# A change to a kernel

A Trainium2 kernel in raw Bass. Each change is traced through the code before it is run; then its result is given, and at the end why.

## The inputs

The reference program's inputs, by name, type and shape:

~~~text
x: float32 [8, 256, 256]
cond_64: float32 [8, 64]
fside_16xSxS_0: float32 [16, 256, 256]
mask_BxS_bk0: bool [8, 256]
L0_cond_wt: float32 [8, 256]
L0_cond_wg: float32 [8, 64]
L0_cond_w_gate: float32 [8, 256, 128]
L0_cond_w_up: float32 [8, 256, 128]
L0_cond_w_down: float32 [8, 128, 256]
L0_cond_sw_gate: float32 [256, 256]
L0_cond_sw_up: float32 [256, 256]
L0_cond_sw_down: float32 [256, 256]
L0_ffn_Wg: float32 [256, 8]
L0_ffn_bg: float32 [8]
L0_ffn_W1: float32 [8, 256, 512]
L0_ffn_b1: float32 [8, 512]
L0_ffn_W2: float32 [8, 512, 256]
L0_ffn_b2: float32 [8, 256]
L1_cond_g_in: float32 [256]
L1_cond_null_attn_bias: float32 [16]
L1_cond_Wq: float32 [256, 1024]
L1_cond_Wkv: float32 [256, 128]
L1_cond_Wo: float32 [1024, 256]
L1_cond_g_out: float32 [256]
L1_ffn_gate_w: float32 [16, 256]
L1_ffn_expert_bias: float32 [16]
L1_ffn_w1: float32 [16, 128, 256]
L1_ffn_b1: float32 [16, 128]
L1_ffn_w2: float32 [16, 256, 128]
L1_ffn_b2: float32 [16, 256]
L1_ffn_w3: float32 [16, 128, 256]
L1_ffn_b3: float32 [16, 128]
L1_ffn_sw1: float32 [256, 256]
L1_ffn_sb1: float32 [256]
L1_ffn_sw2: float32 [256, 256]
L1_ffn_sb2: float32 [256]
L1_ffn_sw3: float32 [256, 256]
L1_ffn_sb3: float32 [256]
~~~

## The kernel

This version passes the check below. Parts that the changes do not touch are left out, as marked.

~~~python
from contextlib import ExitStack
import concourse.bass as bass
from concourse import mybir
F32 = mybir.dt.float32
F16 = mybir.dt.float16
I32 = mybir.dt.int32
U32 = mybir.dt.uint32
U8 = mybir.dt.uint8
ALU = mybir.AluOpType
ACT = mybir.ActivationFunctionType
AX_X = mybir.AxisListType.X
P = 128
BATCH, SEQ, DIM = 8, 256, 256
# ... lines 14 to 16 left out
PAIRS = 2 * TOKENS
# ... lines 18 to 22 left out
HEADS, DH = 16, 64
# ... lines 24 to 33 left out
NPAIR = HEADS // 2
# ... lines 35 to 65 left out
class Ring:
    def __init__(self, sem, name, depth=RING, part_of=None):
        self.sems = part_of.sems[:depth] if part_of else [sem(f"{name}{r}") for r in range(depth)]
        self.count = part_of.count if part_of else [0] * depth
class RingOf(Ring):
    def __init__(self, *parts):
        self.sems = [s for ring, a, z in parts for s in ring.sems[a:z]]
        self.count = [n for ring, a, z in parts for n in ring.count[a:z]]
class Again(Ring):
    def __init__(self, *parts):
        self.sems, self.count = [s for s, n in parts], [n for s, n in parts]
class Use:
    def __init__(self, ring, tiles, dmas=1):
        self.sems, self.dmas = ring.sems, dmas
        self.before = list(ring.count)
        depth = len(ring.sems)
        for r in range(depth):
            ring.count[r] += 16 * dmas * len(range(r, tiles, depth))
        self.after = list(ring.count)
# ... lines 85 to 143 left out
class Attention:
    def __init__(self, sem, loads):
# ... lines 146 to 174 left out
        self.blocks_stored = None
        self.blocks_loaded = None
# ... lines 177 to 183 left out
def build(nc, io):
    ctx = ExitStack()
    with ctx:
# ... lines 187 to 213 left out
        c_wo = c_wo.rearrange("p (j n) -> p j n", j=NPAIR)
# ... lines 215 to 352 left out
        ffn_y = [b[:, 0:DIM] for b in (psY, psM)]
        rows_x = psX[:, :].rearrange("p (k i n) -> p k i n", k=KD, i=QT)
        keys_values_x = psX[:, 0:SEQ]
        values_x = psX[:, SEQ:SEQ + QT * DH].rearrange("p (i n) -> p i n", i=QT)
        y0_dram = nc.dram_tensor("y0_scratch", [TOKENS, DIM], F32, kind="Internal").ap()
        d_in = nc.dram_tensor("d_rows", [16 * TOKENS, ZROW], F32, kind="Internal").ap()
        blocks_dram = nc.dram_tensor("c_blocks", [4, 4, P, PIECE], F32, kind="Internal").ap()
        def by_tile(dram):
            return dram.rearrange("(t p) d -> t p d", p=P)
        def dram_tile(dram, t):
            return by_tile(dram)[bass.ds(t, 1), :, :].rearrange("o p d -> (o p) d")
        consts_made = sem("consts_made")
        first_loaded = sem("first_loaded")
        consts_loaded = sem("consts_loaded")
        x_loaded = sem("x_loaded")
        logitsT_done, logitsT_ready = sem("logitsT_done"), sem("logitsT_ready")
        def done_dmas(use, s0, off):
            each, depth = 16 * use.dmas, len(use.sems)
            return (each // depth) * s0 + each * (off // depth + 1) + use.before[off % depth]
        def wait_dma(eng, use, s0, off):
            eng.wait_ge(use.sems[off % len(use.sems)], done_dmas(use, s0, off))
        def wait_slot_free(eng, use, s0, off):
            wait(eng, use.sems[off % RING], done_dmas(use, s0, off) - 16 * use.dmas)
        def wait_dmas(eng, use):
            for s, n in zip(use.sems, use.after):
                eng.wait_ge(s, n)
        slots_stored, results_moved, tokens_stored = (Ring(sem, n) for n in ("slots_stored", "results_moved", "tokens_stored"))
        rows_gathered_deep = Ring(sem, "rows_gathered", ROWS_DEEP)
        rows_gathered = Ring(sem, "rows_gathered", ROWS, part_of=rows_gathered_deep)
        w1_loaded = Ring(sem, "w1_loaded")
        x_chunk = Use(slots_stored, RING)
        def slot_rows(f, off):
            ring = d_rows if f.name == "df" else rows
            return ring[:, off % len(f.loaded.sems), 0:DIM]
        def rows_landed(f, s0, off):
            return f.loaded.sems[off % len(f.loaded.sems)], done_dmas(f.loaded, s0, off)
        def stage(name, experts, src, loads, eps):
            s = Stage(sem, name, experts, src, 16 * loads, eps)
            s.pair_dram = nc.dram_tensor(f"{name}_pairs", [PAIRS + s.NT * P, DIM], F32, kind="Internal").ap() if name != "a" else None
            s.slot_dram = nc.dram_tensor(f"{name}_slots", [s.NT * P, DIM], F32, kind="Internal").ap() if name == "a" else None
            s.slots_stored = {"a": lambda: Use(slots_stored, (s.NT + 1) // PAIR), "b": lambda: Use(results_moved, s.NT), "d": lambda: None}[name]()
            s.gathered = Use(results_moved, TT, dmas=2) if name == "a" else None
            s.all_routed = 3 if name == "b" else 2
            s.experts = (s.routed, 1) if name == "d" else (s.experts_known, 4)
            s.token_stored = Use(tokens_stored, TT) if name == "b" else None
            return s
        def ffn(name, n, hw, hk, kind, st, w_in, w_out, b_in, b_out):
            f = Ffn(sem, name, n, hw, hk, kind, st, w_in, w_out, b_in, b_out)
            f.loaded = Use(rows_gathered_deep if kind == "leaky" else rows_gathered, n) if kind != "silu" else None
            f.outs = n if kind == "gelu" else (n + 1) // PAIR
            f.h_read = f.h_pre if kind == "gelu" else f.h_ready
            return f
        A = stage("a", 8, io["x"], 4, 1e-20)
        B = stage("b", 8, y0_dram, 3, 1e-9)
        D = stage("d", 16, None, 20, 1e-10)
        fA = ffn("af", A.NT, 256, 1, "leaky", st=A,
                 w_in=lambda j, k, t: a_wr[:, t % (DEEP * PAIR), k * 2 * P + j * P:k * 2 * P + (j + 1) * P],
                 w_out=lambda j, e: one(a_down, e), b_in=None, b_out=None)
        fB = ffn("bf", B.NT, 512, 4, "gelu", st=B,
                 w_in=lambda j, k, r: b_w1[:, r, (k * 4 + j) * P:(k * 4 + j + 1) * P],
                 w_out=lambda j, e: b_w2[:, bass.ds(e, 1), j, :].rearrange("p o n -> p (o n)"),
                 b_in=lambda e: one(b_b1, e).unsqueeze(2).to_broadcast([P, 4, P]), b_out=lambda e: one(b_b2, e))
        fD = ffn("df", D.NT, 256, 1, "silu", st=D,
                 w_in=lambda j, k, t: d_wr[:, t % (DEEP * PAIR), k * 2 * P + j * P:k * 2 * P + (j + 1) * P],
                 w_out=lambda j, e: one(d_w2, e), b_in=lambda j, e: d_b13[:, j, bass.ds(e, 1)], b_out=lambda e: one(d_b2, e))
        a_xT = a_xT.rearrange("p (k t) -> p k t", k=KD)
        def a_x_of(k, q):
            return a_xT[:, k, q * QUAD * P:(q + 1) * QUAD * P]
        def d_x_of(k, q):
            both = acc[:, QUAD * q:QUAD * q + QUAD, :].rearrange("p t n -> p (t n)")
            return both.rearrange("p (b k n) -> p b k n", b=QUAD // QT, k=KD)[:, :, k, :]
        A.rt, B.rt = rt_a, rt_b
        A.shared = Shared(sem, "as", A.tokT_ready, QUAD, a_x_of, a_hT.rearrange("p (r c t) -> p r c t", r=2, c=CHUNKS),
                          a_parts.rearrange("p (r n t) -> p r n t", r=KEPT, n=2), a_sgu, a_sdown, None)
        B.shared = None
        D.shared = Shared(sem, "ds", D.tokT_ready, QUAD // QT, d_x_of, None, d_parts, d_s13, d_s2, d_sb13)
        B.token_ready, D.token_ready = A.combined, sem("d_token_ready")
        D.dispatched = Use(RingOf((rows_gathered_deep, ROWS, ROWS_DEEP)), 4 * BATCH)
        A.ffn, B.ffn, D.ffn = fA, fB, fD
        fA.tiles, fD.tiles = (lambda f: lambda p: range(PAIR * p, min(PAIR * p + PAIR, f.n)))(fA), (lambda f: lambda p: range(PAIR * p, min(PAIR * p + PAIR, f.n)))(fD)
# ... lines 433 to 438 stand in the diff
        class Experts:
            def __init__(self, eng, f, depth=RING):
                self.eng, self.f, self.depth = eng, f, depth
                self.registers = [eng.alloc_register(f"{f.name}_expert{r}") for r in range(depth)]
            def fetch(self, s0, o):
                if live(s0, o, self.f.n):
                    self.eng.reg_load(self.registers[o % self.depth], tile_expert[0:1, bass.ds(s0 + o, 1)])
            def of(self, o):
                return self.eng.snap(self.registers[o % self.depth], min_val=0, max_val=self.f.st.E - 1)
        def logits_of(st, a, z):
            bank, at = (psL, 0) if a < HALF else (psM, HALF)
            return bank[:, (a - at) * st.E:(z - at) * st.E]
        def pe_turn_tokens(pe, st, rows, t, banks, u):
            wait(pe, st.tokT_ready, t - len(banks) + 1)
            for k in range(KD):
                last = pe.transpose(banks[u % len(banks)][:, k, :], rows[:, k * P:(k + 1) * P], ident[:, :])
            last.then_inc(st.tok_turned, 1)
        def pe_warm(pe):
            pe.wait_ge(consts_made, 2)
            for _ in range(8):
                pe.matmul(psM[:, 0:P], ones_f[:, :], ones_f[:, :], start=True, stop=True)
        def pe_cond_logits(pe):
            pe.wait_ge(cond_step, 1)
            pe.matmul(psM[:, 0:64], ones_f[0:64, :], cg[:, :, :].rearrange("p b e -> p (b e)"), start=True, stop=True
                      ).then_inc(cond_step, 1)
        def pe_router_quads(pe, st, w):
            def turn_back(q):
                pe.wait_ge(logitsT_ready, q + 1)
                for t in range(QUAD * q, QUAD * q + QUAD):
                    at = (t % QUAD) * P
                    pe.transpose(logits_of(st, t, t + 1), logitsT[0:st.E, q % 2, at:at + P], ident[0:st.E, 0:st.E]
                                 ).then_inc(st.logits_done, 1)
            def direct(q):
                for t in range(QUAD * q, QUAD * q + QUAD):
                    pe.wait_ge(st.tokT_ready, t + 1)
                    for k in range(KD):
                        last = pe.matmul(logits_of(st, t, t + 1), a_xT[:, k, t * P:(t + 1) * P], w[:, k, :],
                                         start=(k == 0), stop=(k == KD - 1))
                    last.then_inc(st.logits_done, 1)
            quads = TT // QUAD
            for q in range(quads + 1):
                if q < quads:
                    pe.wait_ge(x_chunk.sems[q], 16)
                for t in range(QUAD * q, min(QUAD * q + QUAD, TT)):
                    pe_turn_tokens(pe, st, acc[:, t, :], t, quad_x, t)
                if q == 1:
                    pe.wait_ge(first_loaded, 16 * len(first))
                    pe_cond_logits(pe)
                if 1 <= q < quads:
                    pe.wait_ge(st.tokT_ready, QUAD * q)
                    for k in range(KD):
                        last = pe.matmul(psH[0:st.E, (q - 1) % 2, :], w[:, k, :],
                                         st.shared.x_of(k, q - 1), start=(k == 0), stop=(k == KD - 1))
                    last.then_inc(logitsT_done, 1)
                if q == quads:
                    pe.wait_ge(cond_step, 3)
                if q >= 2:
                    turn_back(q - 2)
                if q == quads:
                    direct(q - 1)
        def pe_router_turn(pe, st, t):
            pe.wait_ge(st.token_ready, t + 1)
            pe_turn_tokens(pe, st, xr[:, t % RING, :], t, router_x, t)
        def pe_router_logits(pe, st, w, t):
            pe.wait_ge(st.tokT_ready, t + 1)
            for k in range(KD):
                last = pe.matmul(logits_of(st, t, t + 1), xrT[:, t % 2, k, :], w[:, k, :],
                                 start=(k == 0), stop=(k == KD - 1))
            last.then_inc(st.logits_done, 1)
        def pe_keep_clock(pe, n):
            for _ in range(n):
                pe.transpose(psY[:, 0:P], ident[:, :], ident[:, :])
        def pe_counts(pe, st):
            n = TT * st.E
            pe.wait_ge(st.onehot_ready, 2)
            oh_et = oh16[:, 0:n].rearrange("p (t e) -> p e t", e=st.E)
            pe.matmul(psM[:, 0:n], before16[:, :], oh_et, start=True, stop=True)
            pe.matmul(psM[:, n:2 * n], ones16[:, :], oh_et, start=True, stop=True).then_inc(st.prefix_done, 1)
        def pe_expert_row(pe, st):
            pe.wait_ge(st.experts_known, 2)
# ... lines 519 to 650 left out
        def act_shared_rest_d(act, sh):
            act.wait_ge(D.routed, D.all_routed)
            act.wait_ge(sh.h_ready, UNITS)
            wait_dmas(act, D.slots_stored)
# ... lines 655 to 849 left out
        def ask_w1(eng, experts, f, s0, o):
            experts.fetch(s0, o)
            e = experts.of(o)
            eng.dma_start(b_w1[:, o % RING, :], io["b_w1"][bass.ds(e, 1), :, :].rearrange("o p n -> (o p) n")
                          ).then_inc(f.w1.sems[o % RING], 16)
# ... lines 855 to 882 left out
        def dve_ffn_b(dve, f):
            experts = Experts(dve, f)
            def body(s0, u):
# ... lines 886 to 892 left out
                if live(s0, u - 2, f.n):
# ... lines 894 to 896 left out
                    wait_slot_free(dve, f.st.slots_stored, s0, u - 2)
# ... lines 898 to 901 left out
        def dve_ffn_pairs(dve, f):
# ... lines 903 to 918 left out
            def results(p):
                n, stored = len(f.tiles(p)), f.st.slots_stored
# ... lines 921 to 1128 left out
                if st is B and t >= ROWS:
                    pool.wait_ge(f.turned, t - ROWS + 1)
                elif st is A and t >= ROWS_DEEP:
                    pool.wait_ge(f.turned, (t - ROWS_DEEP) // PAIR + 1)
                landed, _ = rows_landed(f, 0, t)
                pool.indirect_dma_start(out=slot_rows(f, t), out_offset=None, in_=st.src,
                                        in_offset=bass.IndirectOffsetOnAxis(ap=inv[:, t:t + 1], axis=0)).then_inc(landed, 16)
        def pool_scatter_rows(pool, st, t):
            if t == 0:
                pool.wait_ge(st.routed, 2)
            pool.wait_ge(st.ffn.y_out, t + 1)
            pool.indirect_dma_start(out=st.pair_dram, out_offset=bass.IndirectOffsetOnAxis(ap=home[:, t:t + 1], axis=0),
                                    in_=ys[:, t % RING, :], in_offset=None).then_inc(st.slots_stored.sems[t % RING], 16)
        def pool_scatter_results(pool, st):
            f = st.ffn
            for t in range(st.NT):
                if t % PAIR == 0:
                    pool.wait_ge(f.y_out, t // PAIR + 1)
                    pool.wait_ge(st.homed, 2 * (t // PAIR) + 2)
                pool.indirect_dma_start(out=st.pair_dram, out_offset=bass.IndirectOffsetOnAxis(ap=home[:, t:t + 1], axis=0),
                                        in_=d_ys[:, t % ROWS, :], in_offset=None).then_inc(st.slots_stored.sems[t % ROWS], 16)
        def sp_load_rows(sp, st):
            f = st.ffn
            sp.wait_ge(*st.experts)
            wait_dmas(sp, st.dispatched)
            at = [sp.alloc_register(f"{f.name}_start{r}") for r in range(RING)]
            for t in range(f.n):
                if t >= ROWS:
                    p = (t - ROWS) // PAIR
                    sp.wait_ge(f.turned, p + 1)
                    sp.wait_ge(st.homed, 2 * p + 2)
                sp.reg_load(at[t % RING], tile_start[0:1, t:t + 1])
                row = sp.snap(at[t % RING], min_val=0, max_val=16 * TOKENS - P)
                sp.dma_start(d_rows[:, t % ROWS, :], d_in[bass.ds(row, P), :]).then_inc(f.loaded.sems[t % ROWS], 16)
        def load_results(eng, st, tiles):
            for t in tiles:
                if t < TT - SUMMED:
                    eng.dma_start(pair_rows_d[:, t, :, :], pair_rows(st, t)).then_inc(st.gathered.sems[t], 16)
                else:
                    own = t - (TT - SUMMED)
                    eng.dma_start(sum_rows[:, own, :, :], pair_rows(st, t)).then_inc(st.summed.sems[own], 16)
        def sp_combine(sp, st):
            wait_dmas(sp, st.slots_stored)
            load_results(sp, st, range(0, TT - SUMMED))
            for t in range(TT):
                sp.wait_ge(st.combined, t + 1)
                sp.dma_start(dram_tile(io["out"], t), x2[:, t, :]).then_inc(out_stored.sems[t % RING], 16)
            wait_dmas(sp, out_stored)
        def pool_slots(pool, st, between=None):
            behind = ROWS + 3
            for t in range(ROWS, st.NT + behind):
                if t >= behind:
                    pool_scatter_rows(pool, st, t - behind)
                if t < st.NT:
                    pool_gather_rows(pool, st, t, t + 1)
                if between is not None:
                    between(pool, t)
        def pool_gather_results(pool, st):
            pool.wait_ge(st.routed, st.all_routed)
            wait_dmas(pool, st.slots_stored)
            for t in range(TT):
                if t >= RING:
                    pool.wait_ge(st.combined, t - RING + 1)
                for c in range(2):
                    pool.indirect_dma_start(out=gat[:, t % RING, c, :], out_offset=None, in_=st.slot_dram,
                                            in_offset=bass.IndirectOffsetOnAxis(ap=slot_u[:, c * TT + t:c * TT + t + 1], axis=0)
                                            ).then_inc(st.gathered.sems[t % RING], 16)
        def pair_rows(st, t):
            pairs = st.pair_dram[0:PAIRS, :].rearrange("(t p c) d -> t p c d" if st is D else "(c t p) d -> t p c d", c=2, p=P)
            return pairs[bass.ds(t, 1), :, :, :].rearrange("o p c d -> (o p) c d")
        def sp_store_slots(sp, st):
            f, tiles = st.ffn, by_tile(st.slot_dram).rearrange("t p d -> p t d")
            for p in range(f.outs):
                n, at = len(f.tiles(p)), PAIR * (p % 2)
                sp.wait_ge(f.y_out, p + 1)
                sp.dma_start(tiles[:, PAIR * p:PAIR * p + n, :], ys[:, at:at + n, :]).then_inc(st.slots_stored.sems[p % RING], 16)
        def sp_store_tokens(sp, st, store):
            def body(s0, u):
                sp.wait_ge(st.combined, s0 + u + 1)
                store(s0, u)
# ... lines 1209 to 1217 stand in the diff
                last = pe.matmul(psM[:, 0:DIM], nv2[:, 0:1].to_broadcast([P, P]), c_wo[:, j, :], start=(j == 0), stop=(j == NPAIR - 1))
            last.then_inc(C.null_mm, 1)
        def pe_queries(pe, k, j, odd, b):
            if j == 0:
                pe.wait_ge(C.xnT_ready, 2 * b + 2)
            wait(pe, C.qr_ready, k if k < 2 else k - k % 2)
            for c in range(KD):
                last = pe.matmul(psY[:, (k % 2) * SEQ:(k % 2 + 1) * SEQ], c_wq[:, c, j * P:(j + 1) * P], c_xnT[:, odd, c, :],
                                 start=(c == 0), stop=(c == KD - 1))
            last.then_inc(C.qr_mm, 1)
        def pe_scores(pe, p, j, b):
            pe.wait_ge(C.qr_ready, p + 1)
            if j == 0:
                pe.wait_ge(C.kvT_ready, 3 * b + 2)
            wait(pe, C.score_ready, 2 * (p - 1))
            for i, (a, z) in enumerate(((0, KEYS0), (KEYS0, KEYS))):
                for o in range(2):
                    half = slice(DH * o, DH * o + DH)
                    last = pe.matmul(psS[j % 2][:, o, a:z], c_qr[half, j % 2, i * P:(i + 1) * P], c_kT[half, i:i + z - a],
                                     start=True, stop=True)
            last.then_inc(C.s_mm, 1)
        def pe_sum(pe, p, j, b):
            wait_dma(pe, C.blocks_loaded, 0, p)
            if j == 0:
                pe.wait_ge(C.v_ready, b + 1)
            wait(pe, C.o_ready, p - p % 2)
            sums = psL[:, :].rearrange("p (i r a q) -> p i r a q", i=QT, r=2, q=32)[:, :, p % 2, :, :]
            weights = c_x2[p % 4][:, :, 0:2 * (QT + 1), :].rearrange("p a (o i) q -> p o i a q", o=2)
            for n, queries, blocks in ((0, slice(0, QT), slice(0, QT)), (1, slice(1, QT), slice(QT, QT + 1))):
                for o in range(2):
                    last = pe.matmul(sums[DH * o:DH * o + DH, queries, :, :],
                                     c_v[:, b % 2, n, :], weights[:, o, blocks, :, :], start=(n == 0), stop=(n == 1))
            last.then_inc(C.pv_mm, 1)
        def pe_out(pe, p, j, b):
            pe.wait_ge(C.o_ready, p + 1)
            if j == 0:
                wait(pe, C.out_raw, 2 * b)
            for i in range(QT):
                last = pe.matmul(psM[:, i * DIM:(i + 1) * DIM], c_oT[:, i, p % 2, :], c_wo[:, j, :],
                                 start=(j == 0 and i == 0), stop=(j == NPAIR - 1), skip_group_check=True)
            last.then_inc(C.wo_mm, 1)
        def pe_rows(pe, b):
            pe.wait_ge(C.xn_ready, 2 * b + 2)
            wait(pe, C.v_ready, b)
            if b >= 3:
                pe.wait_ge(D.tokT_ready, b - 2)
            for i in range(QT):
                for k in range(KD):
                    last = pe.transpose(rows_x[:, k, i, :], c_xn[:, i, k * P:(k + 1) * P], ident[:, :])
            last.then_inc(C.xn_turned, 1)
        def pe_kv(pe, b, odd):
            pe.wait_ge(C.xnT_ready, 2 * b + 2)
            for k in range(KD):
                last = pe.matmul(keys_values_x, c_wkv[:, k, :], c_xnT[:, odd, k, :],
                                 start=(k == 0), stop=(k == KD - 1))
            last.then_inc(C.kv_mm, 1)
        def pe_v_turn(pe, b):
            pe.wait_ge(C.kvT_ready, 3 * b + 3)
            for i in range(QT):
                last = pe.transpose(values_x[:, i, :], c_vT[DH:P, i * P:(i + 1) * P], ident[DH:P, DH:P])
            last.then_inc(C.v_turned, 1)
        def pe_z_turn(pe, b):
            if b == BATCH - 1:
                pe.wait_ge(D.psx_read, 2 * b - 1)
            elif b == BATCH - 2:
                pe.wait_ge(D.tokT_ready, b)
            else:
                pe.wait_ge(C.v_ready, b + 3)
            pe.wait_ge(D.token_ready, 4 * b + 2)
            for i in range(QT):
                for k in range(KD):
                    last = pe.transpose(rows_x[:, k, i, :], d_stage[:, b % 2, 0, i, k * P:(k + 1) * P], ident[:, :])
            last.then_inc(D.tok_turned, 1)
        def pe_z_logits(pe, b, bank):
            pe.wait_ge(D.tokT_ready, b + 1)
            zT = acc[:, QT * b:QT * b + QT, :].rearrange("p i n -> p (i n)").rearrange("p (k i n) -> p k i n", k=KD, i=QT)
            for i in range(QT):
                for k in range(KD):
                    last = pe.matmul(bank[:, 16 * i:16 * i + 16], zT[:, k, i, :], d_gw[:, k, :], start=(k == 0), stop=(k == KD - 1))
            last.then_inc(D.logits_done, 1)
# ... lines 1298 to 1340 left out
        def pe_batch(pe, b, odd, first, last):
            pairs = NPAIR * BATCH
            for k in range(NPAIR // 2):
                a = NPAIR * b + 2 * k
                x = a - LAG
                for p in (a + 2, a + 3):
                    if p < pairs:
                        pe_scores(pe, p, p % NPAIR, p // NPAIR)
                for s in (x, x + 1):
                    if s >= 0:
                        pe_sum(pe, s, s % NPAIR, s // NPAIR)
# ... lines 1352 to 1359 left out
                for p in (a + 4, a + 5):
                    if p < pairs:
                        pe_queries(pe, p, p % NPAIR, p // NPAIR % 2, p // NPAIR)
                if k == 2 and last:
                    pe.wait_ge(D.weights_loaded, D.loads)
                    pe.wait_ge(C.qr_ready, pairs)
# ... lines 1366 to 1368 left out
                for s in (x, x + 1):
                    if s >= 0:
                        pe_out(pe, s, s % NPAIR, s // NPAIR)
# ... lines 1372 to 1386 left out
        def pe_attention(pe):
# ... lines 1388 to 1399 left out
            first = NPAIR * (BATCH - 1)
            for j in range(NPAIR - LAG, NPAIR, 2):
                for i in (j, j + 1):
                    pe_sum(pe, first + i, i, BATCH - 1)
                if j == NPAIR - LAG:
# ... lines 1405 to 1455 left out
        def act_load_d(act, p):
            n = p - NPAIR - 12
# ... lines 1458 to 1481 left out
        def act_batch(act, b, odd, first, last):
            for j in range(NPAIR):
                p = 8 * b + j
                more = not (last and j == NPAIR - 1)
                if first and j == 5:
                    act_rowsT(act, b + 1, 1 - odd)
                if j % 2 == 0 and p + 2 < NPAIR * BATCH:
# ... lines 1489 to 1530 left out
        def dve_first_batch(dve):
            for i, landed in enumerate((first_pair.sems[0], C.pairs_loaded)):
                row = x2[:, i, :]
                dve.wait_ge(landed, first_pair.after[0] if i == 0 else 16)
# ... lines 1535 to 1574 left out
        def dve_blocks(dve, p, j, o):
            n = ORDER.index(o)
            dve.wait_ge(C.p_ready, 4 * p + 2 * n + 2)
            if p >= 4 and n == 0:
                wait_dma(dve, C.blocks_stored, 0, p - 4)
            nc.vector.transpose(out=c_x1[p % 4][:, :, (QT + 1) * o:(QT + 1) * (o + 1), :].rearrange("p b i q -> p i b q"),
                                in_=c_p[:, j % 2, o, 1:1 + BLOCK].rearrange("p (i b q) -> p i b q", b=4, q=32)).then_inc(C.blocks_turned, 1)
        def dve_o(dve, p):
            dve.wait_ge(C.pv_mm, p + 2)
            wait_dma(dve, C.blocks_loaded, 0, p)
            wait_dma(dve, C.blocks_loaded, 0, p + 1)
# ... lines 1586 to 1747 left out
        def dve_batch(dve, b, odd, first, last):
            for j in range(NPAIR):
                p = 8 * b + j
                more = not (last and j == NPAIR - 1)
# ... lines 1752 to 1777 left out
        def dve_attention(dve):
# ... lines 1779 to 1795 left out
            for j in range(NPAIR - LAG - 2, NPAIR, 2):
                dve_o(dve, NPAIR * (BATCH - 1) + j)
# ... lines 1798 to 1881 left out
        def pool_dispatch(pool, b, n):
# ... lines 1883 to 1888 left out
            pool.indirect_dma_start(out=d_in, out_offset=bass.IndirectOffsetOnAxis(ap=t_dest[:, b % 2, n:n + 1], axis=0),
                                    in_=d_stage[:, b % 2, c, i, :], in_offset=None).then_inc(D.dispatched.sems[n], 16)
        def pool_batch(pool, b, odd, first, last):
            for j in range(NPAIR):
                p = 8 * b + j
                over = (j + 2) // NPAIR
                for n, o in enumerate(ORDER):
                    early = j == 6 and b + 2 < BATCH
                    h = 2 * j + n - 12 if early else 2 * j + n if first else 2 * j + n + 2
                    due = early or (h <= 2 * QT and not last)
                    if due:
                        pool_pairs_wait(pool, b + 2 if early else b + 1, h)
                    if j == 4 and n == 0:
                        pool.wait_ge(C.xn_ready, 2 * b + 2)
                    if not (last and over):
                        pool_bm(pool, b + over, p + 2, (j + 2) % NPAIR, o)
                    if due:
                        pool_pairs(pool, b + 2 if early else b + 1, h)
                    if (j, n) == ((3, 0) if first else (2, 1)) and not last:
                        pool_row_rstd(pool, b + 1)
                    if j == 4 and n == 0:
                        pool_add_bias(pool, b)
                    if j in (4, 5) and b >= 3:
                        pool_dispatch(pool, b - 3, 2 * (j - 4) + n)
                    if j == 6 and n == 1 and last:
                        pool_stage_free(pool, b - 1, 0)
                        pool_stage_free(pool, b - 1, 1)
                        for m in range(2 * QT):
                            pool_dispatch(pool, b - 2, m)
                    if (j, n) == ((7, 0) if last else (6, 1)) and not first:
                        pool_out_rstd(pool, b - 1)
                    if j == 7 and n == 1 and not first:
                        pool.wait_ge(C.z_step, 2 * b)
                        pool_z(pool, b - 1)
                        pool_z_again(pool, b - 1)
        def pool_biases(pool, t):
            n = t - RING - 20
            if n == 0:
                pool.wait_ge(C.loaded, C.loads)
            if n in (0, 1):
                a = (0, KEYS - 1)[n]
                pool.tensor_copy(c_bias[:, :, a:a + 1].rearrange("p h o -> p (h o)"), nullb[:, :]).then_inc(C.bias_ready, 1)
            elif n in (2, 4):
                a = (1, KEYS0 + P)[(n - 2) // 2]
                own = c_bias[:, :, a:a + P].rearrange("p h (b k) -> p h b k", b=4)
                pool.affine_select(out=own, in_=own, compare_op=ALU.is_ge, fill=-HIDDEN_KEY, base=0,
                                   pattern=[[0, HEADS], [-1, 4], [-4, 32]], channel_multiplier=1).then_inc(C.bias_ready, 1)
            elif n == 6:
                pool.memset(stage_flat, 0.0).then_inc(C.bias_ready, 1)
        def pool_attention(pool):
            for mask in c_mp:
                for a in (0, KEYS - 1):
                    pool.memset(mask[:, a:a + 1], 0.0).then_inc(C.bias_ready, 1)
            pool.wait_ge(C.bias_ready, 9)
            for p in range(2):
                for o in ORDER:
                    pool_bm(pool, 0, p, p, o)
            pool_row_rstd(pool, 0)
            batches(pool, pool_batch)
            pool_out_rstd(pool, BATCH - 1)
            pool.wait_ge(C.z_step, 2 * BATCH)
            pool_z(pool, BATCH - 1)
            pool_z_again(pool, BATCH - 1)
            for b in (BATCH - 2, BATCH - 1):
                for n in range(2 * QT):
                    pool_dispatch(pool, b, n)
        def sp_first_pairs(sp):
            for landed, i in ((first_pair.sems[0], 0), (C.pairs_loaded, 1)):
                sp.dma_start(c_gat[:, i, :, :], pair_rows(B, i)).then_inc(landed, 16)
        def sp_pairs(sp, b):
            wait(sp, B.combined, 2 * b)
            for i in range(QT):
                sp.dma_start(c_gat[:, i, :, :], pair_rows(B, 2 * b + i)).then_inc(C.pairs_loaded, 16)
        def sp_clear_rows(sp):
            sp.wait_ge(C.bias_ready, 5)
            first_rows = d_in.rearrange("(e s) n -> e s n", e=16)[:, 0:P, :].rearrange("e p n -> p e n")
            sp.dma_start(first_rows, stage_zero.unsqueeze(1).to_broadcast([P, 16, ZROW])).then_inc(D.zeroed, 16)
        def sp_store_blocks(sp, p):
            r = p % 4
            sp.wait_ge(C.blocks_turned, 3 * p + 3)
# ... lines 1969 to 1975 stand in the diff
            wait(sp, C.o_ready, p - 3)
            if p >= 2:
                wait_dma(sp, C.blocks_loaded, 0, p - 2)
            sp.dma_start(c_x2[p % 4].rearrange("p a n q -> p a (n q)"), blocks_dram[r].rearrange("a s m -> s a m")
                         ).then_inc(C.blocks_loaded.sems[p % 2], 16)
        def sp_attention(sp):
            sp_clear_rows(sp)
            wait_dmas(sp, B.slots_stored)
            sp_first_pairs(sp)
            sp_pairs(sp, 1)
            sp.wait_ge(fB.y_out, B.NT)
            pairs = NPAIR * BATCH
# ... lines 1988 to 1998 stand in the diff
            load_broadcast(sp, d_b2, "d_b2", D.weights_loaded)
        def weighted(st, c, u, t, dst, base):
            return nc.vector.scalar_tensor_tensor(out=dst, in0=gat[:, u, c, :], scalar=gates[:, c, t:t + 1], in1=base,
                                                  op0=ALU.mult, op1=ALU.add)
        block = ctx.enter_context(nc.Block())
        out_stored = Use(tokens_stored, TT)
        first = [(a_wt, "a_wt"), (condT, "condT"), (a_wgT, "a_wgT")]
        small = [(b_wg, "b_wg"), (d_gw, "d_gw"), (g_in, "g_in"),
                 (nv2, "nv2"), (nk2, "nk2")]
        spread = [(b_bg, "b_bg"), (d_eb, "d_eb"), (g_out, "g_out"), (d_sb2, "d_sb2"), (nvb, "nvb"), (nullb, "nullb"), (mask8, "mask")]
        again = Again((A.weights_loaded, A.loads), (B.weights_loaded, B.loads), (C.loaded, C.loads), (first_loaded, 16 * len(first)),
                      (consts_loaded, 16 * (len(small) + len(spread))), (x_loaded, 16), (D.zeroed, 16), (C.pairs_loaded, 16 * (TT - 1)))
        D.gathered = Use(RingOf((rows_loaded, 0, ROWS), (again, 0, 2)), TT - SUMMED)
        D.summed = Use(RingOf((again, 2, 2 + SUMMED)), SUMMED)
        def load_all(eng, pairs, s):
            for dst, name in pairs:
                eng.dma_start(dst[:], io[name]).then_inc(s, 16)
        @block.sync
        def _(sp):
            x_tiles = io["x"].rearrange("(t p) d -> p t d", p=P)
            for q in range(TT // QUAD):
                sp.dma_start(acc[:, q * QUAD:(q + 1) * QUAD, :], x_tiles[:, q * QUAD:(q + 1) * QUAD, :]
                             ).then_inc(x_chunk.sems[q], 16)
            for dst, name in ((a_sgu, "a_sgu"), (a_sdown, "a_sdown"), (a_gu, "a_gu"), (a_down, "a_down")):
                sp.dma_start(dst, io[name]).then_inc(A.weights_loaded, 16)
            load_all(sp, small, consts_loaded)
            for dst, name in spread:
                load_broadcast(sp, dst[:], name, consts_loaded)
            sp.dma_start(b_w2, io["b_w2"]).then_inc(B.weights_loaded, 16)
            sp.dma_start(b_b1, io["b_b1"]).then_inc(B.weights_loaded, 16)
            load_broadcast(sp, b_b2, "b_b2", B.weights_loaded)
            def store_y0(s0, u):
                sp.dma_start(dram_tile(y0_dram, s0 + u), xr[:, u, :]).then_inc(B.token_stored.sems[u], 16)
            sp_store_slots(sp, A)
            sp_store_tokens(sp, A, store_y0)
            sp_first_w1(sp, fB)
            sp.wait_ge(fB.turned, RING)
            sp.dma_start(x2[:, :, :], x_tiles).then_inc(x_loaded, 16)
            for n, (dst, name) in enumerate(((c_wq, "c_wq"), (c_wkv, "c_wkv"), (c_wo, "c_wo"))):
                sp.wait_ge(fB.turned, 2 * RING + 2 * n)
                sp.dma_start(dst, io[name]).then_inc(C.loaded, 16)
            bias = io["fside"].rearrange("h (i p) j -> i p h j", p=P)
            sp.dma_start(c_bias[:, :, 1:KEYS0], bias[0, :, :, 0:P]).then_inc(C.loaded, 16)
            sp.wait_ge(fB.turned, 4 * RING)
            sp.dma_start(c_bias[:, :, KEYS0:KEYS - 1], bias[1]).then_inc(C.loaded, 16)
            sp_attention(sp)
            sp_load_rows(sp, D)
            sp_combine(sp, D)
        @block.scalar
        def _(act):
            load_all(act, first, first_loaded)
            act_router_quads(act, A)
            act_route(act, A)
            act_shared_keep(act, A.shared, 0)
            act_experts(act, A)
            act_shared_keep(act, A.shared, 1)
            act_expert_row(act, A)
            act_rows(act, A)
            act_shared_keep(act, A.shared, 2)
            act_ffn_pairs(act, fA)
            act_shared_rest_a(act, A.shared)
            act_route(act, B)
            act_experts(act, B)
            act_expert_row(act, B)
            act_rows(act, B)
            nc.scalar.activation(a_wgT[:, :], a_wgT[:, :], ACT.Gelu)
            act_ffn_b(act, fB)
            act_attention(act)
            act_dispatch_end(act)
            act_ffn_pairs(act, fD)
            act_shared_rest_d(act, D.shared)
        n_consts = 16 * (len(small) + len(spread))
        cond_step = sem("cond_step")
        @block.gpsimd
        def _(pool):
            pool.memset(ident[:, :], 0.0).then_inc(consts_made, 1)
            pool.memset(ones_f[:, :], 1.0).then_inc(consts_made, 1)
            pool.memset(minus_half[:, :], -0.5).then_inc(consts_made, 1)
            pool.memset(ones16[:, :], 1.0).then_inc(consts_made, 1)
            pool.memset(not_first[:, :, :], 1.0).then_inc(consts_made, 1)
# ... lines 2079 to 2266 left out
~~~

## The check

Each version is built for the chip and then run in the instruction-level simulator with its race detector on. The run must end, and the outputs must be finite and agree with the reference within bounds. A version can fail by a data race, a semaphore race, a deadlock, NaN or inf, wrong values, a read of memory that it has not written, or a refusal by the build. The simulator fills memory that was never written with NaN and refuses most reads of bytes that still belong to an earlier tile.

## Change 1, to the kernel above

~~~diff
--- before.py
+++ after.py
@@ -433,6 +433,7 @@
         fA.w_ring, fA.w_of = a_wr, lambda e: a_gu[:, bass.ds(e, 1), :, :].rearrange("p o k n -> p (o k n)")
         fD.w_ring, fD.w_of = d_wr, lambda e: d_w13[:, bass.ds(e, 1), :, :].rearrange("p o k n -> p (o k n)")
         fB.w1 = Use(w1_loaded, fB.n)
+        blocks_stored = Use(slots_stored, NPAIR * BATCH)
         rows_loaded = RingOf((w1_loaded, 0, RING), (slots_stored, 0, RING))
         fD.loaded = Use(rows_loaded, fD.n)
         D.slots_stored = Use(rows_gathered, fD.n)
@@ -1209,9 +1210,9 @@
             steps(sp, TT, body, 0, 0)
         C = Attention(sem, 16 * 5)
         first_pair = Use(tokens_stored, 1)
-        C.blocks_stored = Use(RingOf((tokens_stored, 0, 2)), NPAIR * BATCH)
+        C.blocks_stored = blocks_stored
         C.blocks_loaded = Use(RingOf((tokens_stored, 2, 4)), NPAIR * BATCH)
-        tokens_stored.count = C.blocks_stored.after + C.blocks_loaded.after
+        tokens_stored.count = tokens_stored.count[0:2] + C.blocks_loaded.after
         def pe_null(pe):
             pe.wait_ge(C.kT_fixed, 2)
             for j in range(NPAIR):
@@ -1969,7 +1970,7 @@
             if p >= 4:
                 wait_dma(sp, C.blocks_loaded, 0, p - 4)
             sp.dma_start(blocks_dram[r].rearrange("a (k b) m -> (a k) (b m)", b=4), c_x1[p % 4].rearrange("p b n q -> p (b n q)")
-                         ).then_inc(C.blocks_stored.sems[p % 2], 16)
+                         ).then_inc(C.blocks_stored.sems[p % 4], 16)
         def sp_load_blocks(sp, p):
             r = p % 4
             wait_dma(sp, C.blocks_stored, 0, p)
@@ -1988,11 +1989,13 @@
             for a in range(0, pairs, 2):
                 for p in (a, a + 1):
                     sp_store_blocks(sp, p)
-                for p in (a, a + 1):
-                    sp_load_blocks(sp, p)
+                    if a >= 2:
+                        sp_load_blocks(sp, p - 2)
                 for e in (a - NPAIR, a - NPAIR + 1):
                     if 0 <= e < 8:
                         sp.dma_start(d_w13[:, e:e + 1, :, :], io["d_w13"][:, e:e + 1, :, :]).then_inc(D.weights_loaded, 16)
+            for p in (pairs - 2, pairs - 1):
+                sp_load_blocks(sp, p)
             sp.wait_ge(C.o_ready, pairs)
             sp.wait_ge(D.weights_loaded, D.loads)
             sp.dma_start(d_w13[:, 8:16, :, :], io["d_w13"][:, 8:16, :, :]).then_inc(D.weights_loaded, 16)
~~~

### Trace

1. The diff, hunk by hunk.
   - Hunk 1 adds `blocks_stored = Use(slots_stored, NPAIR * BATCH)` before `rows_loaded` copies the counts. It touches the `slots_stored` semaphores.
   - Hunk 2 points `C.blocks_stored` at it and rebuilds `tokens_stored.count` from its first two entries plus `C.blocks_loaded.after`.
   - Hunk 3 moves the store's increment from `sems[p % 2]` to `sems[p % 4]`.
   - Hunk 4 reorders SP: store p is followed by load p-2, with the last two loads after the loop. It touches `c_x1`, `c_x2`, `blocks_dram`, and the place of the `d_w13` DMAs.

2. Count of `slots_stored`. The passing code splits `tokens_stored` as (0,2) and (2,4) and concatenates the two lists into `tokens_stored.count`, so that ring has four entries. `slots_stored` is built by the same `Ring(sem, n)` with default depth RING, so it also has four. NPAIR is 8 and BATCH is 8, giving 64 stores, 16 per semaphore, so 256 is added to each. `done_dmas(use, 0, p)` gives 16*(p//4+1) + before[p%4]. For p=0 that is before[0]+16, for p=5 before[1]+32, for p=63 before[3]+256. The increments go to `sems[p % 4]`, the same index that `wait_dma` uses. Consistent.

3. Do later users of `slots_stored` see the 256? `rows_loaded = RingOf(...)` is formed on the next line and copies the new counts. `fD.loaded = Use(rows_loaded, fD.n)` takes them as `before`, and D.gathered is formed from `rows_loaded` later. Earlier users, `x_chunk` and `A.slots_stored`, were counted before it in build order: `A = stage(...)` stands above. In time the order is x chunks, A slots, block stores, D rows, which matches.

4. `tokens_stored`. Before, entries 0 and 1 carried the block stores. Now no store increments them, and `count[0:2]` keeps B.token_stored plus `first_pair`, which added 16 to entry 0. Entries 2 and 3 take `C.blocks_loaded.after`. `out_stored = Use(tokens_stored, TT)` starts from that list, so `wait_dmas(sp, out_stored)` expects what the queue delivers.

5. Could two increments meet one wait on the shared semaphores? A's last stores are awaited by `wait_dmas(pool, st.slots_stored)` in `pool_gather_results`, whose results feed combining and then `sp_store_tokens`, which waits on `st.combined` on SP itself. The first block store follows on SP. At the other end, SP waits for stores 60 to 63 in the loads of 60 to 63 before `sp_load_rows`. Within attention, store p+4 shares a semaphore with store p. It first waits for load p, which had waited for store p, and its `blocks_turned` wait follows DVE's `wait_dma(dve, C.blocks_stored, 0, p - 4)`. With two semaphores, store p+2 would now precede the wait for store p; the four semaphores are what separate them. The Trainium skill's DMA page warns that two DMAs in flight on one semaphore can fill each other's count, and that situation does not arise here.

6. SP by hand. a=0: store 0, store 1. a=2: store 2, load 0, store 3, load 1. a=4: store 4 (waits load 0, already issued), load 2, store 5 (waits load 1), load 3. a=62: store 62, load 60, store 63, load 61; then loads 62 and 63. Store p's `wait_dma(sp, C.blocks_loaded, 0, p - 4)` names a load issued two pairs earlier, so SP never waits on its own future instruction. Each pair is loaded exactly once.

7. Memory hazards. `blocks_dram[p % 4]` is rewritten by store p only after load p-4 has completed. Load p waits for store p. `c_x1[p % 4]` is rewritten by DVE only after store p-4. `c_x2[p % 4]` is overwritten by load p after `wait(sp, C.o_ready, p - 3)`, which covers pair p-4. `blocks_loaded.sems[p % 2]` is guarded by the wait for load p-2. All four bounds still hold.

8. Does the delayed load close a cycle? Load x+1 now needs blocks of x+3 turned by DVE. In `pe_batch`, `pe_scores` for a+2 and a+3 precede `pe_sum` for a-LAG and a-LAG+1, and the sum's load needs blocks a-LAG+3. LAG itself is left out, but the tail of `pe_attention` steps by 2 from `NPAIR - LAG`, with a branch for the first trip, which suggests 4. Then blocks a-1 suffice, and their scores were issued an iteration earlier.

9. DVE side. The tail of `dve_attention` starts `dve_o` at `NPAIR - LAG - 2`, so inside the loop the last step at a=62 reaches 60-LAG at most. `dve_o(s)` waits for load s+1, hence blocks s+3 = a+1-LAG, which with LAG 4 is a-3, already turned. In the other direction, load p waits for `dve_o(p-4)`, expected near DVE step p+2. Blocks there need stores up to about p-1, and stores through p+2 are already issued. No cycle appears. The interior of `dve_batch` is left out, so the place of next-batch work against this is not visible.

10. The `d_w13[:, e]` DMAs for e = 0 to 7. At a=8 they used to follow load 9, whose wait was `o_ready` 6. Now they follow load 7, whose wait is `o_ready` 4. `blocks_turned` 30 still precedes them. Could the destination alias a buffer freed only by the later wait? The layout is left out. The printed code guards experts 8 to 15 with `o_ready` 64, while 0 to 7 are paced by pairs after `sp.wait_ge(fB.y_out, B.NT)`, so a release at exactly `o_ready` 6 is improbable.

11. Weighing. The counts, increments and waits agree, and no operand shape changes. The riskiest new access is store p+2 issued ahead of load p, closed by the four semaphores and the wait for load p-2 before buffer p+2 is reused. Residual risk lies in the hidden DVE order and the layout of `d_w13`. The forecast is that the version passes.

Verdict before the run: it passes the check (chance of passing: 82 in 100).

### Result

The version passed the check. It also gave the right result on a Trainium2 chip.

## Why change 1 passed

A near version failed with a semaphore race:

~~~text
SemaphoreRace: SP (I-211) waits for semaphore $114 tokens_stored0 >= 96, which can be met by SP (I-205) (incremented it to 96) and also by SP (I-209) (incremented it to 112): on hardware the wait may pass after either.
~~~

From that version to this one:

~~~diff
--- before.py
+++ after.py
@@ -434,4 +434,5 @@
         fD.w_ring, fD.w_of = d_wr, lambda e: d_w13[:, bass.ds(e, 1), :, :].rearrange("p o k n -> p (o k n)")
         fB.w1 = Use(w1_loaded, fB.n)
+        blocks_stored = Use(slots_stored, NPAIR * BATCH)
         rows_loaded = RingOf((w1_loaded, 0, RING), (slots_stored, 0, RING))
         fD.loaded = Use(rows_loaded, fD.n)
@@ -1210,7 +1211,7 @@
         C = Attention(sem, 16 * 5)
         first_pair = Use(tokens_stored, 1)
-        C.blocks_stored = Use(RingOf((tokens_stored, 0, 2)), NPAIR * BATCH)
+        C.blocks_stored = blocks_stored
         C.blocks_loaded = Use(RingOf((tokens_stored, 2, 4)), NPAIR * BATCH)
-        tokens_stored.count = C.blocks_stored.after + C.blocks_loaded.after
+        tokens_stored.count = tokens_stored.count[0:2] + C.blocks_loaded.after
         def pe_null(pe):
             pe.wait_ge(C.kT_fixed, 2)
@@ -1970,5 +1971,5 @@
                 wait_dma(sp, C.blocks_loaded, 0, p - 4)
             sp.dma_start(blocks_dram[r].rearrange("a (k b) m -> (a k) (b m)", b=4), c_x1[p % 4].rearrange("p b n q -> p (b n q)")
-                         ).then_inc(C.blocks_stored.sems[p % 2], 16)
+                         ).then_inc(C.blocks_stored.sems[p % 4], 16)
         def sp_load_blocks(sp, p):
             r = p % 4
~~~

The new order on SP is the place that could break. At `a=2` it issues store 2, and only then load 0, whose `wait_dma(sp, C.blocks_stored, 0, p)` asks for store 0. The near version has this order but keeps two semaphores, incremented through `sems[p % 2]`, so stores 0 and 2 share `tokens_stored0`.

Its message fits that count. B's tokens bring the semaphore to 64, `first_pair` to 80, store 0 to 96 and store 2 to 112. The wait is `>= 96`, so I-205 is likely store 0, I-209 store 2 and I-211 the wait of load 0. With both stores in flight the wait may pass on the wrong one. The rule for a wait on the first DMA's count comes from the message, and the Trainium skill's DMA page warns of the same case, advising one semaphore per in-flight slot.

Here `Use(slots_stored, NPAIR * BATCH)` and `sems[p % 4]` give four semaphores. Store p+4 is the next to share with store p, and SP issues it after `wait_dma(sp, C.blocks_loaded, 0, p - 4)` has seen load p, which itself waited for store p. Before the change, load 0 waited for store 0 before store 2 was issued, so two semaphores sufficed.

The trace in hindsight. The forecast was right, and step 5 decided it: it named the exact fault of the near version, store p+2 ahead of the wait for store p, and the chain that closes it for four semaphores. Step 8 is false in "whose scores were issued an iteration earlier": with LAG 4, the scores of pair a-1 are issued in the iteration at a-4, two iterations earlier; the one at a-2 issues a and a+1.

Steps 8 and 9 assumed LAG 4, whose line is left out, and step 10 guessed about the layout of `d_w13`. The pass shows no deadlock in the run and no race found there in the simulator; the chip run gave the right result.

To carry over. When a reordering lets more DMAs be in flight before the wait for the first, recount how many can share one semaphore between a DMA's issue and its wait. Then check that the ring depth, the increment index and the counts inherited by later users agree.
